# A change to a kernel

A Trainium2 kernel in raw Bass. Each change is traced through the code before it is run; then its result is given, and at the end why.

## The inputs

From the reference program:

~~~python
kernel_name = 'mk_early_fusion_d1_tok_img1024_r4_b3f18a'
~~~

The reference program's inputs, by name, type and shape:

~~~text
x: float32 [32, 3, 224, 224]
txt: float32 [32, 77, 256]
L0_tok_W: float32 [768, 256]
L0_tok_bias: float32 [256]
L0_tok_ln1_g: float32 [768]
L0_tok_ln1_b: float32 [768]
L0_tok_ln2_g: float32 [256]
L0_tok_ln2_b: float32 [256]
L0_attn_w_in: float32 [512, 256]
L0_attn_b_in: float32 [512]
L0_attn_A: float32 [256, 64]
L0_attn_Bm: float32 [256, 64]
L0_attn_Cm: float32 [256, 64]
L0_attn_Dv: float32 [256]
L0_attn_w_out: float32 [256, 256]
L0_attn_b_out: float32 [256]
L0_attn_g_norm: float32 [256]
L0_ffn_w_gate: int32 [768, 256]
L0_ffn_w_up: int32 [768, 256]
L0_ffn_w_down: int32 [256, 768]
~~~

## The kernel

This version passes the check below. Parts that the changes do not touch are left out, as marked.

~~~python
import numpy as np
import concourse.bass as bass
from concourse import mybir
from contextlib import ExitStack
FP32 = mybir.dt.float32
FP16 = mybir.dt.float16
INT32 = mybir.dt.int32
BF16 = mybir.dt.bfloat16
ACT = mybir.ActivationFunctionType
ALU = mybir.AluOpType
B = 32
CH, IMG, PATCH = 3, 224, 16
ROW = IMG // PATCH
NTXT = 77
L = ROW * ROW + NTXT
D, S, HID = 256, 64, 768
DB = D // 128
HB = HID // 128
STEPS = ROW // 2
TOK = B * STEPS
PT = TOK // 2
IMG_GROUPS = ROW
GROUPS = -(-L // ROW)
LAST = L - (GROUPS - 1) * ROW
LAST_STEPS = (LAST + 1) // 2
EARLY = 4
CHUNKS = 8
DL = 16
CW = DL * B
SLOTS = STEPS * CHUNKS
RG = 4
READ_AT = 2
NU = 4
KF = CH * PATCH * PATCH // 128
RAWP = CH * B
X_SCALE, B_SCALE = 16.0, 64.0
U_SCALE = X_SCALE * B_SCALE
EPS = 1e-5
RMS_EPS = 1e-6
DEQUANT = 1.0 / 127.0
EXACT = 256.0
ACT_SCALE = 2.0 ** -6
C_ID, C_AVG, C_HI, C_LO, C_D0, C_D1, C_READ = 0, 128, 224, 225, 226, 227, 228
C_COLS = C_READ + STEPS * 2 * 32
def span(first, end):
    return tuple(range(first, end))
PLANS = {
    "image": dict(
        shrink=(3, 3, 4, 5, 6, 6, 8, 8), turn=(9, 10, 12, 12, 13, 14, 15, 16), attend=(16, 16), average=(23, 26),
        embed=(19, 20, 21, 22, 22, 23, 24, 27, 27, 28, 28, 32), turn_fx=(30, 33),
        ffn_gate=(35, 38, 42, 45, 48, 50), ffn_up=(37, 40, 43, 46, 49, 51), turn_xa=(39,),
        project=(41, 41, 43, 49), finish=(8, 11), raw_patch=(9, 9, 10, 11, 15, 15, 16, 17, 18, 19, 20, 21, 22, 23),
        raw_means=(23,), raw_deviation=(27,), raw_variance=(29,), attn_bias=(20,), res_stats=(24,),
        res_variance=(27,), res_shift=(29,), fx_low_part=(35, 36), tok_stats=(29, 35), tok_shift=(32, 42),
        ln_stats=(37,), ln_shift=(39,), raw_shift=(38,), x_low_part=(43,), silu=(52,),
        ffn_silu=(38, 42, 45, 48, 51, 53), ffn_product=(40, 42, 46, 49, 51, 53), y_copy=(3,),
        xT_copy=(10, 10, 11, 12, 13, 14, 15, 16), fx_apply=(25, 25, 27, 27), fxT_copy=(31, 33),
        tok_normalise=(31, 40), ln_apply=(38,), xaT_copy=(39,), x_copy=(41,), gate_copy=(49,),
        ffn_tanh=(36, 39, 43, 46, 49, 51), act_high_part=(41, 43, 47, 48, 53, 53),
        normalise=(43, 44, 46, 47, 50, 53, 54)),
    "text": dict(
        shrink=(1, 2, 3, 4, 5, 6, 7, 8), attend=(16, 16), turn_fx=(31, 31), ffn_gate=(35, 38, 41, 43, 47, 50),
        ffn_up=(36, 39, 42, 45, 48, 51), turn_xa=(15,), project=(17, 19, 34, 34), finish=(6, 12), attn_bias=(20,),
        res_stats=(23,), res_variance=(27,), res_shift=(28,), fx_low_part=(34, 37), ln_stats=(11,), ln_shift=(12,),
        x_low_part=(32,), silu=(38,), ffn_silu=(38, 41, 44, 48, 50, 53), ffn_product=(39, 42, 45, 49, 51, 54),
        y_copy=(3,), fx_apply=(28, 28, 29, 29), fxT_copy=(31, 31), ln_apply=(11,), xaT_copy=(16,), x_copy=(23,),
        gate_copy=(34,), ffn_tanh=(35, 38, 41, 44, 47, 50), act_high_part=(38, 41, 46, 49, 50, 54)),
    "last": dict(
        shrink=(1, 2, 3, 3, 5, 6, 8, 9), attend=(17, 17), turn_fx=(30, 30), ffn_gate=(33, 37, 40, 43, 46, 50),
        ffn_up=(35, 37, 41, 44, 47, 50), finish=(8, 13), attn_bias=(20,), res_stats=(26,), res_variance=(27,),
        res_shift=(28,), fx_low_part=(35, 35), ffn_silu=(38, 40, 44, 48, 51, 54),
        ffn_product=(39, 42, 45, 48, 51, 54), y_copy=(3,), fx_apply=(27, 27, 28, 28), fxT_copy=(30, 30),
        ffn_tanh=(35, 41, 41, 45, 48, 51), act_high_part=(41, 44, 47, 50, 52, 54)),
    "first": dict(
        turn=(0, 1, 2, 3, 4, 5, 6, 7), average=(14, 18), embed=(9, 10, 11, 12, 13, 14, 15, 16, 17, 18, 19, 20),
        turn_xa=(24,), project=(24, 24, 34, 35),
        raw_patch=(10, 10, 10, 10, 10, 10, 10, 10, 10, 10, 10, 10, 10, 10), raw_means=(10,), raw_deviation=(17,),
        raw_variance=(19,), tok_stats=(15, 22), tok_shift=(16, 23), ln_stats=(18,), ln_shift=(18,),
        raw_shift=(24,), x_low_part=(25,), silu=(35,), xT_copy=(1, 2, 3, 4, 5, 6, 8, 8), tok_normalise=(16, 24),
        ln_apply=(19,), xaT_copy=(22,), x_copy=(24,), gate_copy=(34,), normalise=(26, 26, 26, 26, 30, 30, 30),
        ffn_turn=(21, 21, 21, 26, 27, 28, 29, 30, 31, 32, 33), count_large=(43,), flag_large=(41,),
        ffn_even=(21, 22, 27, 29, 31, 33), ffn_odd=(22, 27, 29, 31, 33)),
    "second": dict(
        turn=(5, 5, 6, 7, 8, 9, 10, 11), average=(25, 27), embed=(12, 13, 14, 15, 17, 17, 18, 19, 20, 21, 22, 23),
        turn_xa=(32,), project=(34, 34, 40, 44), raw_patch=(8, 9, 10, 11, 12, 13, 13, 14, 15, 16, 17, 18, 19, 20),
        raw_means=(23,), raw_deviation=(29,), raw_variance=(30,), tok_stats=(21, 27), tok_shift=(23, 31),
        ln_stats=(29,), ln_shift=(32,), raw_shift=(34,), x_low_part=(40,), silu=(46,),
        xT_copy=(5, 6, 7, 8, 9, 10, 11, 12), tok_normalise=(21, 30), ln_apply=(31,), xaT_copy=(32,), x_copy=(35,),
        gate_copy=(42,), normalise=(36, 40, 42, 43, 47, 49, 51)),
}
POOL_ORDER = {
    "image": (
        ("gating", 0), ("residual", 0), ("res_rsqrt", 0), ("token_rsqrt", 0), ("raw_rsqrt", 0), ("token_tiles", 0),
        ("token_rsqrt", 1), ("ln_rsqrt", 0), ("token_tiles", 1), ("act_low_part", 0), ("act_low_part", 1),
        ("normalise", 0), ("act_low_part", 2), ("skip_term", 0), ("normalise", 1), ("normalise", 2),
        ("normalise", 3), ("normalise", 4), ("act_low_part", 3), ("act_low_part", 4), ("normalise", 5),
        ("normalise", 6), ("act_low_part", 5)),
    "text": (
        ("ln_rsqrt", 0), ("gating", 0), ("residual", 0), ("res_rsqrt", 0), ("skip_term", 0), ("act_low_part", 0),
        ("act_low_part", 1), ("act_low_part", 2), ("act_low_part", 3), ("act_low_part", 4), ("act_low_part", 5)),
    "last": (
        ("gating", 0), ("residual", 0), ("res_rsqrt", 0), ("skip_term", 0), ("act_low_part", 0),
        ("act_low_part", 1), ("act_low_part", 2), ("act_low_part", 3), ("act_low_part", 4), ("act_low_part", 5)),
    "first": (
        ("token_rsqrt", 0), ("token_tiles", 0), ("ln_rsqrt", 0), ("token_rsqrt", 1), ("raw_rsqrt", 0),
        ("token_tiles", 1), ("normalise", 0), ("normalise", 1), ("normalise", 2), ("normalise", 3),
        ("normalise", 4), ("normalise", 5), ("normalise", 6), ("skip_term", 0)),
    "second": (
        ("token_rsqrt", 0), ("token_tiles", 0), ("ln_rsqrt", 0), ("token_rsqrt", 1), ("raw_rsqrt", 0),
        ("token_tiles", 1), ("normalise", 0), ("normalise", 1), ("normalise", 2), ("normalise", 3),
        ("normalise", 4), ("normalise", 5), ("skip_term", 0), ("normalise", 6)),
}
def kind_of(i, image, pre):
    if isinstance(i, int) and i == 0:
        return "first"
    if isinstance(i, int) and i == 1:
        return "second"
    return "image" if image else "text" if pre else "last"
def parts_at(plan, name, slot):
    return [n for n, at in enumerate(plan.get(name, ())) if at == slot]
def constant_table():
    t = np.zeros((128, C_COLS), np.float32)
    p = np.arange(128)
    t[:, C_ID:C_ID + 128] = np.eye(128)
    for a in range(RAWP):
        for c in range(CH):
            t[a, C_AVG + c * B + a % B] = 1.0 / CH
    t[:, C_HI] = (p // 2) % 2 == 0
    t[:, C_LO] = (p // 2) % 2 == 1
    t[:, C_D0] = (p // 4) % 2 == 0
    t[:, C_D1] = (p // 4) % 2 == 1
    for tau in range(STEPS):
        for k in range(2):
            t[p, C_READ + (tau * 2 + k) * 32 + 4 * tau + 2 * (p // S) + k] = 1.0
    return t
def build(nc, x, txt, W, tok_bias, ln1_g, ln1_b, ln2_g, ln2_b, w_in, b_in, A, Bm, Cm, Dv, w_out, b_out,
          g_norm, w_gate, w_up, w_down, consts, out):
    scan_scr = nc.dram_tensor("scan_scr", [D, 4, TOK], FP16).ap()
    gate_scr = nc.dram_tensor("gate_scr", [GROUPS, 128, 2, DB * TOK], FP32).ap()
    tok_scr = nc.dram_tensor("tok_scr", [GROUPS, PT, 4, D], FP32).ap()
    y_scr = nc.dram_tensor("y_scr", [4, DL, STEPS, 2, DB * B], FP32).ap()
    ctx = ExitStack()
    with ctx:
        def sb(name, shape, dt=FP32):
            return ctx.enter_context(nc.sbuf_tensor(name, shape, dt))
        def sem(name):
            return ctx.enter_context(nc.semaphore(name))
        cst = sb("cst", [128, C_COLS])
        ident = cst[:, C_ID:C_ID + 128]
        tok_w = sb("tok_w", [128, KF, D])
        in_w = sb("in_w", [128, DB, 2 * D])
        out_w = sb("out_w", [128, DB, D])
        gate_w = sb("gate_w", [128, DB, HID])
        up_w = sb("up_w", [128, DB, HID])
        down_w = sb("down_w", [128, HB, D])
        large = sb("large", [128, 8])
        large_flag = sb("large_flag", [1, 1], INT32)
        rows = sb("rows", [PT, 4, D])
        cols = sb("cols", [128, 4 * DB])
        a_col = sb("a_col", [128, CHUNKS * DL])
        b_st = sb("b_st", [128, CHUNKS, 2 * S], FP16)
        read_st = sb("read_st", [128, STEPS, 2, 32])
        half_th = sb("half_th", [128, 1])
        h = sb("h", [128, CHUNKS, CW])
        x_diag = sb("x_diag", [128, CHUNKS, DL, TOK], FP16)
        y_fx = sb("y_fx", [128, 2 * CW])
        y_sb = y_fx[:, 0:CW]
        raw = sb("raw", [RAWP, PATCH, ROW, PATCH])
        rawn = sb("rawn", [RAWP, ROW, PATCH * PATCH])
        raw_st = sb("raw_st", [RAWP, ROW, 6])
        raw_mv = sb("raw_mv", [RAWP, ROW, 2])
        raw_s = sb("raw_s", [RAWP, 7, ROW])
        xT_act = sb("xT_act", [128, KF * 2 * TOK])
        xT = xT_act[:, :].rearrange("p (f a t) -> p f a t", f=KF, a=2)
        act_hi, act_lo = (xT_act[:, n * HB * 2 * PT:(n + 1) * HB * 2 * PT].bitcast(FP16)
                          .rearrange("p (k t) -> p k t", k=HB) for n in range(2))
        tok = sb("tok", [PT, 4, D])
        tok_st = sb("tok_st", [PT, 4, 6])
        tok_mv = sb("tok_mv", [PT, 4, 2])
        tok_s = sb("tok_s", [PT, 3, 4])
        ln_st = sb("ln_st", [PT, 2, 6])
        ln_mv = sb("ln_mv", [PT, 2, 2])
        ln_s = sb("ln_s", [PT, 3, 2])
        xa = sb("xa", [PT, 2, D])
        xaT = sb("xaT", [128, DB, TOK])
        xf = sb("xf", [128, DB, TOK])
        x_hi = sb("x_hi", [128, DB, TOK], FP16)
        x_lo = sb("x_lo", [128, DB, TOK], FP16)
        gf = sb("gf", [128, DB, TOK])
        gth = sb("gth", [128, DB, TOK])
        gate_o = sb("gate_o", [128, 2, DB, TOK])
        yT = sb("yT", [128, STEPS, DB, B])
        gate_fx = sb("gate_fx", [128, 2 * DB * TOK])
        gate_i = gate_fx[:, :].rearrange("p (a k t) -> p a k t", a=2, k=DB)
        fx_hi, fx_lo = (gate_fx[:, n * DB * TOK:(n + 1) * DB * TOK].bitcast(FP16)
                        .rearrange("p (j t) -> p j t", j=DB) for n in range(2))
        zT = sb("zT", [128, DB, TOK])
        attn = sb("attn", [PT, 2, D])
        res = sb("res", [PT, 4, D])
        res_st = sb("res_st", [PT, 4, 6])
        res_mv = sb("res_mv", [PT, 4, 2])
        res_s = sb("res_s", [PT, 3, 4])
        fx = y_fx[0:PT, :].rearrange("p (k d) -> p k d", k=4)
        fxT = sb("fxT", [128, DB, 4 * PT])
        fth = sb("fth", [128, 4 * PT])
        fsg = sb("fsg", [128, 4 * PT])
        act = sb("act", [128, HB, 4 * PT])
        U = [ctx.enter_context(nc.psum_tensor(f"U{n}", [128, CW], FP32)) for n in range(NU)]
        Y = ctx.enter_context(nc.psum_tensor("Y", [128, CW], FP32))
        P = [ctx.enter_context(nc.psum_tensor(f"P{n}", [128, 512], FP32)) for n in range(3)]
        stage = x_diag[:, :, :, :].rearrange("p c l t -> p (c l t)").bitcast(FP32)
        STAGED = 4608
        WORDS = CHUNKS * DL * TOK // 2
        def staged(at, n):
            return stage[:, at:at + n]
        w_in_r = staged(0, 4 * D).rearrange("p (k d) -> p k d", k=4)
        w_out_r = staged(1024, 2 * D).rearrange("p (k d) -> p k d", k=2)
        a_r = staged(1536, 2 * S)
        c_r = staged(1664, 2 * S)
        b_r = staged(1792, CHUNKS * S).rearrange("p (c s) -> p c s", c=CHUNKS)
        b_d = staged(2304, CHUNKS * S).rearrange("p (c s) -> p c s", c=CHUNKS)
        b_t = staged(2816, CHUNKS * S).rearrange("p (c s) -> p c s", c=CHUNKS)
        b_h = staged(3328, CHUNKS * S // 2).bitcast(FP16).rearrange("p (c s) -> p c s", c=CHUNKS)
        g1 = staged(3584, KF)
        b1 = staged(3592, KF)
        ones = staged(3600, 128)
        b1_rep = staged(3728, KF * PT).rearrange("p (k t) -> p k t", k=KF)
        c_dup = staged(4400, 2 * S)
        c_sum = staged(4528, 1)
        act_w = act[:, :, :].rearrange("p k t -> p (k t)")
        ffn_r = [(act_w[:, 0:6 * D], w_gate, 0, 6), (act_w[:, 6 * D:10 * D], w_up, 0, 4), (gate_fx[:, 0:2 * D], w_up, 4, 2),
                 (y_fx[:, 0:HID], w_down, 0, 1), (fxT[:, :, :].rearrange("p j t -> p (j t)")[:, 0:HID], w_down, 1, 1)]
        def ffn_block(w, k, j):
            for where, m, k0, n in ffn_r:
                if m is w and k0 <= k < k0 + n:
                    at = (k - k0) * w.shape[1] + j * 128
                    return where[:, at:at + 128]
        s_cst = sem("s_cst")
        s_ld = sem("s_ld")
        s_int = sem("s_int")
        s_half = sem("s_half")
        s_rep = sem("s_rep")
        s_flt = sem("s_flt")
        s_max = sem("s_max")
        s_flag = sem("s_flag")
        s_ffn_tr = sem("s_ffn_tr")
        s_ffn_even = sem("s_ffn_even")
        s_ffn_odd = sem("s_ffn_odd")
        s_free = sem("s_free")
        s_row = sem("s_row")
        s_sum = sem("s_sum")
        s_own = sem("s_own")
        s_bias = sem("s_bias")
        s_csum = sem("s_csum")
        s_large = sem("s_large")
        s_tr = sem("s_tr")
        s_ev = sem("s_ev")
        s_zero = sem("s_zero")
        s_bits = sem("s_bits")
        raw_in = sem("raw_in")
        turns = []
        for j in range(DB):
            turns.append(([w_in_r[:, k, j * 128:j * 128 + 128] for k in range(4)], in_w[:, j, :], cols[:, 6 + j:7 + j]))
            turns.append(([w_out_r[:, k, j * 128:j * 128 + 128] for k in range(2)], out_w[:, j, :], 0.5))
        turns.append(([a_r], a_col[:, :], U_SCALE))
        ffn_turns = []
        for w, dst in ((w_gate, gate_w), (w_up, up_w)):
            for j in range(DB):
                for k0, k1 in ((0, 4), (4, HB)):
                    ffn_turns.append(([ffn_block(w, k, j) for k in range(k0, k1)], dst[:, j, k0 * 128:k1 * 128]))
        for j in range(0, HB, 2):
            ffn_turns.append(([ffn_block(w_down, k, jj) for jj in (j, j + 1) for k in range(DB)],
                              down_w[:, j:j + 2, :].rearrange("p j d -> p (j d)")))
        def setup_sync(sp):
            def load(dst, src, **slow):
                sp.dma_start(dst, src, **slow).then_inc(s_ld, 16)
            sp.dma_start(raw[:, :, :, :], raw_rows(x, 0)).then_inc(raw_in, 16)
            sp.dma_start(cst[:, :], consts).then_inc(s_cst, 16)
            load(tok_w[:, :, :], W.rearrange("(h k c) e -> k h c e", h=2, c=CH))
            load(g1, ln1_g.rearrange("(h k c) -> k h c", h=2, c=CH))
            load(b1, ln1_b.rearrange("(h k c) -> k h c", h=2, c=CH))
            load(w_in_r, w_in.rearrange("(k p) d -> p k d", p=128))
            load(w_out_r, w_out.rearrange("(k p) d -> p k d", p=128))
            load(a_r, A.rearrange("(p two) s -> p (two s)", two=2))
            load(c_r, Cm.rearrange("(p two) s -> p (two s)", two=2))
            for q in range(4):
                load(b_r[q:128:4, :, :], Bm.rearrange("(c r) s -> r c s", c=CHUNKS))
            for n, v in enumerate((tok_bias, ln2_g, ln2_b, b_out)):
                load(rows[:, n, :], v.rearrange("(a d) -> a d", a=1).to_broadcast([PT, D]))
            load(cols[:, 0:4], b_in.rearrange("(k p) -> p k", p=128), allow_slow_non_contiguous=True)
            load(cols[:, 4:6], Dv.rearrange("(k p) -> p k", p=128), allow_slow_non_contiguous=True)
            load(cols[:, 6:8], g_norm.rearrange("(k p) -> p k", p=128), allow_slow_non_contiguous=True)
            for where, w, k0, n in ffn_r:
                sp.dma_start(where.bitcast(INT32).rearrange("p (k d) -> p k d", k=n),
                             w.rearrange("(k p) d -> p k d", p=128)[:, k0:k0 + n, :]).then_inc(s_int, 16)
        LOADS = 7 + 4 + 4 + 3
        def setup_vector(dve):
            count = [0]
            def own(ins):
                count[0] += 1
                ins.then_inc(s_own, 1)
            dve.memset(half_th[:, :], -0.5).then_inc(s_half, 1)
            vector_body(dve, -1, **AHEAD)
            dve.wait_ge(s_cst, 16)
            dve.wait_ge(s_ld, 16 * LOADS)
            own(dve.memset(ones, 1.0))
            own(dve.tensor_scalar(b_h, b_r, B_SCALE, None, ALU.mult))
            own(dve.tensor_tensor(c_dup[:, 0:S], c_r[:, 0:S], c_r[:, S:2 * S], ALU.add))
            own(dve.tensor_tensor(c_dup[:, S:2 * S], c_r[:, 0:S], c_r[:, S:2 * S], ALU.add))
            dve.wait_ge(s_own, count[0])
            for f in range(KF):
                last = dve.tensor_scalar(b1_rep[:, f, :], ones[:, 0:PT], b1[:, f:f + 1], None, ALU.mult)
            last.then_inc(s_rep, 1)
            own(dve.scalar_tensor_tensor(b_d, b_r, B_SCALE, b_h, ALU.mult, ALU.subtract))
            own(dve.tensor_scalar(b_t, b_h, cst[:, C_HI:C_HI + 1], None, ALU.mult))
            dve.wait_ge(s_own, count[0])
            own(dve.scalar_tensor_tensor(b_d, b_d, cst[:, C_LO:C_LO + 1], b_t, ALU.mult, ALU.add))
            dve.wait_ge(s_own, count[0])
            for d2, c in ((0, C_D0), (1, C_D1)):
                own(dve.tensor_scalar(b_st[:, :, d2 * S:d2 * S + S], b_d, cst[:, c:c + 1], None, ALU.mult))
            dve.wait_ge(s_bias, 1)
            dve.tensor_tensor(rows[:, 0, :], P[2][0:PT, 0:D], rows[:, 0, :], ALU.add).then_inc(s_row, 1)
            for f in range(KF):
                own(dve.tensor_scalar(tok_w[:, f, :], tok_w[:, f, :], g1[:, f:f + 1], None, ALU.mult))
            dve.wait_ge(s_csum, 1)
            dve.tensor_copy(c_sum, P[2][:, 0:1]).then_inc(s_sum, 1)
            dve.wait_ge(s_sum, 1)
            own(dve.tensor_scalar(read_st[:, :, :, :], cst[:, C_READ:C_COLS].rearrange("p (t k m) -> p t k m", k=2, m=32),
                                  c_sum, None, ALU.mult))
            dve.wait_ge(s_own, count[0])
            dve.wait_ge(s_ev, len(turns))
            dve.sem_inc(s_free, 1)
            dve.memset(stage[:, 0:STAGED // 2].bitcast(INT32), 0)
        def setup_gpsimd(gp):
            gp.memset(h[:, :, :].rearrange("p c n -> p (c n)").bitcast(INT32), 0).then_inc(s_zero, 1)
            gp.memset(stage[:, STAGED:WORDS].bitcast(INT32), 0)
            gp.wait_ge(s_half, 1)
            gpsimd_body(gp, -1, **AHEAD)
            gp.wait_ge(s_free, 1)
            gp.memset(stage[:, STAGED // 2:STAGED].bitcast(INT32), 0)
        def setup_tensor(pe):
            pe.wait_ge(s_cst, 16)
            pe.wait_ge(s_zero, 1)
            for n in range(NU - 1):
                pe.matmul(U[n][:, :], ident, h[:, 0, :], start=True, stop=True).then_inc(s_bits, 1)
            tensor_body(pe, -1, general=False, **AHEAD)
# ... lines 347 to 351 left out
            pe.matmul(P[2][:, 0:1], c_dup, ones[:, 0:1], start=True, stop=True).then_inc(s_csum, 1)
            for n, (blocks, _, _) in enumerate(turns):
                if n == 0:
                    pe.wait_ge(raw_small, 5)
# ... lines 356 to 373 left out
        def ffn_turn(pe, n):
            blocks, _ = ffn_turns[n]
            if n == 0:
                pe.wait_ge(s_flt, len(ffn_r))
            if n >= 2 and n % 2 == 0:
                pe.wait_ge(s_ffn_even, n // 2)
            if n >= 2 and n % 2 == 1:
                pe.wait_ge(s_ffn_odd, n // 2)
            for k, src in enumerate(blocks):
                mm = pe.transpose((Y, U[NU - 1])[n % 2][:, k * 128:k * 128 + 128], src, ident)
            mm.then_inc(s_ffn_tr, 1)
        def ffn_even(sc, n):
            blocks, dst = ffn_turns[2 * n]
            sc.wait_ge(s_ffn_tr, 2 * n + 1)
            sc.activation(dst, Y[:, 0:128 * len(blocks)], ACT.Copy).then_inc(s_ffn_even, 1)
        def ffn_odd(dve, n):
            blocks, dst = ffn_turns[2 * n + 1]
            dve.wait_ge(s_ffn_tr, 2 * n + 2)
            dve.tensor_copy(dst, U[NU - 1][:, 0:128 * len(blocks)]).then_inc(s_ffn_odd, 1)
        def count_large(pe):
            pe.wait_ge(s_max, len(ffn_r) + 3)
            pe.wait_ge(s_ffn_even, (len(ffn_turns) + 1) // 2)
            pe.matmul(Y[0:1, 0:1], large[:, 6:7], large[:, 7:8], start=True, stop=True).then_inc(s_large, 1)
            pe.wait_ge(s_ffn_odd, len(ffn_turns) // 2)
            pe.matmul(U[NU - 1][:, :], ident, h[:, 0, :], start=True, stop=True).then_inc(s_bits, 1)
        def flag_large(dve):
            dve.wait_ge(s_large, 1)
            dve.tensor_scalar(large_flag[:, :], Y[0:1, 0:1], 0.5, None, ALU.is_gt).then_inc(s_flag, 1)
        def setup_scalar(sc):
            scalar_body(sc, -1, **AHEAD)
            for n, (blocks, dst, scale) in enumerate(turns):
                sc.wait_ge(s_tr, n + 1)
                sc.activation(dst, P[n % 2][:, 0:128 * len(blocks)], ACT.Copy, scale=scale).then_inc(s_ev, 1)
# ... lines 407 to 419 left out
        tok_g = sem("tok_g")
        tok_done = sem("tok_done")
        txt_in = sem("txt_in")
        ln_small = sem("ln_small")
        ln_rstd = sem("ln_rstd")
        xa_done = sem("xa_done")
        xa_ps = sem("xa_ps")
        xaT_done = sem("xaT_done")
        proj_ps = sem("proj_ps")
        xf_done = sem("xf_done")
        x_hi_done = sem("x_hi_done")
        x_lo_done = sem("x_lo_done")
        gf_done = sem("gf_done")
        gth_done = sem("gth_done")
        gate_done = sem("gate_done")
        scan_wr = sem("scan_wr")
        gate_wr = sem("gate_wr")
        tok_wr = sem("tok_wr")
        diag_early = sem("diag_early")
        diag_late = sem("diag_late")
        grown = sem("grown")
        driven = sem("driven")
        squashed = sem("squashed")
        y_ps = sem("y_ps")
        y_out = sem("y_out")
        y_wr = sem("y_wr")
        y_ld = sem("y_ld")
        gate_ld = sem("gate_ld")
        res_ld = sem("res_ld")
        z_sum = sem("z_sum")
        z_done = sem("z_done")
        attn_ps = sem("attn_ps")
        attn_done = sem("attn_done")
        res_done = sem("res_done")
        res_small = sem("res_small")
        res_rstd = sem("res_rstd")
        fx_done = sem("fx_done")
        fx_ps = sem("fx_ps")
        fxT_done = sem("fxT_done")
        fx_lo_done = sem("fx_lo_done")
        ffn_g_ps = sem("ffn_g_ps")
        ffn_u_ps = sem("ffn_u_ps")
        fth_done = sem("fth_done")
        fsg_done = sem("fsg_done")
        act_done = sem("act_done")
        act_hi_done = sem("act_hi_done")
        act_lo_done = sem("act_lo_done")
        down_ps = sem("down_ps")
        out_done = sem("out_done")
        stored = sem("stored")
        passed = sem("passed")
        def due(count):
            return not (isinstance(count, int) and count <= 0)
        def bank_of(slot):
            return slot % NU
        def bank_user(slot):
            if slot >= NU:
                return slot - NU
            return max(n for n in range(SLOTS) if bank_of(n) == bank_of(slot)) - SLOTS
        def halves(t):
            return t.rearrange("b (t two) d -> two b t d", two=2)
        def sync_body(sp, i, image, ahead, pre, scan, post, down, steps, last_pre=False, last_down=False):
            r, g, s, q, d = i + 1, i, i - 1, i - 2, i - 3
            if ahead:
                sp.wait_ge(norm_even, r * STEPS)
                sp.sem_inc(passed, 1)
                sp.wait_ge(norm_odd, r * STEPS)
                sp.sem_inc(passed, 1)
                sp.dma_start(raw[:, :, :, :], raw_rows(x, r)).then_inc(raw_in, 16)
            if post:
                sp.wait_ge(y_out, q + 1)
                sp.sem_inc(passed, 1)
                if due(q * 32):
                    sp.wait_ge(y_ld, q * 32)
                    sp.sem_inc(passed, 1)
                for c4 in range(4):
                    sp.dma_start(y_scr[c4].rearrange("l t two (k b) -> (t two k) l b", b=B),
                                 y_sb[c4 * 32:c4 * 32 + 4 * STEPS, :].rearrange("p (l b) -> p l b", b=B)).then_inc(y_wr, 16)
                sp.wait_ge(gate_wr, (q + 1) * 16)
                sp.sem_inc(passed, 1)
                if due(q * HB):
                    sp.wait_ge(ffn_u_ps, q * HB)
                    sp.sem_inc(passed, 1)
                sp.dma_start(gate_fx[:, :].rearrange("p (a n) -> p a n", a=2), gate_scr[q]).then_inc(gate_ld, 16)
            if pre and not image:
                sp.wait_ge(tok_wr, g * 16)
                sp.sem_inc(passed, 1)
                sp.wait_ge(xa_done, g * 2)
                sp.sem_inc(passed, 1)
                t0 = (g - IMG_GROUPS) * ROW
                if last_pre:
                    for n in range(LAST):
                        for hf in range(2):
                            sp.dma_start(tok[n // 2:n // 2 + 15 * STEPS + 1:STEPS, (n % 2) * 2 + hf, :],
                                         txt[hf * 16:hf * 16 + 16, t0 + n, :]).then_inc(txt_in, 16)
                else:
                    src = halves(txt[:, bass.ds(t0, ROW), :])
                    for par in range(2):
                        for hf in range(2):
                            sp.dma_start(tok[:, par * 2 + hf, :], src[par][hf * 16:hf * 16 + 16]).then_inc(txt_in, 16)
            if post:
                sp.wait_ge(y_wr, (q + 1) * 64)
                sp.sem_inc(passed, 1)
                for d2 in range(2):
                    sp.dma_start(yT[d2:127 + d2:2, :, :, :].rearrange("p t k b -> p t (k b)"),
                                 y_scr[:, :, :, d2, :].rearrange("c l t n -> (c l) t n")).then_inc(y_ld, 16)
            if down:
                for pair in range(2):
                    sp.wait_ge(out_done, d * 2 + pair + 1)
                    sp.sem_inc(passed, 1)
                    for hf in range(2):
                        k = pair * 2 + hf
                        if last_down:
                            for n in range(pair, LAST, 2):
                                sp.dma_start(out[hf * 16:hf * 16 + 16, d * ROW + n, :],
                                             res[n // 2:n // 2 + 15 * STEPS + 1:STEPS, k, :]).then_inc(stored, 16)
                        else:
                            dst = halves(out[:, bass.ds(d * ROW, ROW), :])
                            sp.dma_start(dst[pair][hf * 16:hf * 16 + 16], res[:, k, :]).then_inc(stored, 16)
            if post:
                if due(q * 64):
                    sp.wait_ge(stored, q * 64)
                    sp.sem_inc(passed, 1)
                sp.wait_ge(tok_wr, (q + 1) * 16)
                sp.sem_inc(passed, 1)
                sp.dma_start(res[:, :, :], tok_scr[q]).then_inc(res_ld, 16)
            if scan and steps > EARLY:
                sp.wait_ge(scan_wr, (s + 1) * 64)
                sp.sem_inc(passed, 1)
                if due(s * SLOTS):
                    sp.wait_ge(driven, s * SLOTS)
                    sp.sem_inc(passed, 1)
                load_diag(sp, EARLY, STEPS, diag_late)
            if pre:
                if image:
                    sp.wait_ge(tok_done, (g + 1) * 2)
                    sp.sem_inc(passed, 1)
                elif last_pre:
                    sp.wait_ge(txt_in, (g - IMG_GROUPS) * 64 + LAST * 2 * 16)
                    sp.sem_inc(passed, 1)
                else:
                    sp.wait_ge(txt_in, (g - IMG_GROUPS + 1) * 64)
                    sp.sem_inc(passed, 1)
                sp.dma_start(tok_scr[g], tok[:, :, :]).then_inc(tok_wr, 16)
                if due(g * 256):
                    sp.wait_ge(diag_early, g * 256)
                    sp.sem_inc(passed, 1)
                    sp.wait_ge(diag_late, g * 256)
                    sp.sem_inc(passed, 1)
                for xpart, (part, done) in enumerate(((x_hi, x_hi_done), (x_lo, x_lo_done))):
                    sp.wait_ge(done, g + 1)
                    sp.sem_inc(passed, 1)
                    for bpart in range(2):
                        sp.dma_start(scan_scr.rearrange("(k p) r t -> r p k t", k=DB)[bpart * 2 + xpart],
                                     part[:, :, :]).then_inc(scan_wr, 16)
                sp.wait_ge(scan_wr, (g + 1) * 64)
                sp.sem_inc(passed, 1)
                if scan:
                    sp.wait_ge(driven, s * SLOTS + EARLY * CHUNKS)
                    sp.sem_inc(passed, 1)
                load_diag(sp, 0, EARLY, diag_early)
                sp.wait_ge(gate_done, (g + 1) * 3)
                sp.sem_inc(passed, 1)
                sp.dma_start(gate_scr[g], gate_o[:, :, :, :].rearrange("p a k t -> p a (k t)")).then_inc(gate_wr, 16)
        def load_diag(sp, t0, t1, done):
            for l in range(DL):
                sp.dma_start(x_diag[l * 8:l * 8 + 8, :, l, t0 * B:t1 * B],
                             scan_scr.rearrange("(c l two) r t -> l (two r) c t", c=CHUNKS, two=2)[l][:, :, t0 * B:t1 * B])\
                    .then_inc(done, 16)
        def vector_body(dve, i, image, ahead, pre, scan, post, down, steps):
            r, g, s, q, d = i + 1, i, i - 1, i - 2, i - 3
            plan = PLANS[kind_of(i, image, pre)]
            def grow(slot):
                t, c = divmod(slot, CHUNKS)
                if due(s * SLOTS + bank_user(slot) + 1):
                    dve.wait_ge(squashed, s * SLOTS + bank_user(slot) + 1)
                dve.tensor_tensor(U[bank_of(slot)][:, :].rearrange("p (l b) -> p l b", b=B),
                                  h[:, c, :].rearrange("p (l b) -> p l b", b=B),
                                  a_col[:, c * DL:c * DL + DL].unsqueeze(2).to_broadcast([128, DL, B]),
                                  ALU.mult).then_inc(grown, 1)
            def raw_patch(w):
                dve.wait_ge(raw_in, (r + 1) * 16)
                dve.bn_stats(raw_st[:, w, :], raw[:, :, w, :]).then_inc(raw_stats, 1)
            def raw_means():
                dve.wait_ge(raw_stats, (r + 1) * ROW)
                dve.sem_inc(passed, 1)
                for w in range(ROW):
                    dve.bn_aggr(raw_mv[:, w, :], raw_st[:, w, :]).then_inc(raw_aggr, 1)
            def raw_deviation():
                dve.wait_ge(avg_ps, r * 2 + 1)
                dve.tensor_copy(raw_s[:, 0, :], P[0][0:RAWP, 0:ROW]).then_inc(raw_small, 1)
                dve.wait_ge(raw_small, r * 6 + 1)
                dve.tensor_tensor(raw_s[:, 1, :], raw_mv[:, :, 0], raw_s[:, 0, :], ALU.subtract).then_inc(raw_small, 1)
                dve.wait_ge(raw_small, r * 6 + 2)
                dve.tensor_tensor(raw_s[:, 2, :], raw_s[:, 1, :], raw_s[:, 1, :], ALU.mult).then_inc(raw_small, 1)
                dve.wait_ge(raw_small, r * 6 + 3)
                dve.tensor_tensor(raw_s[:, 3, :], raw_mv[:, :, 1], raw_s[:, 2, :], ALU.add).then_inc(raw_small, 1)
            def raw_variance():
                dve.wait_ge(avg_ps, r * 2 + 2)
                dve.tensor_scalar(raw_s[:, 4, :], P[0][0:RAWP, 0:ROW], EPS, None, ALU.add).then_inc(raw_small, 1)
            def raw_shift():
                dve.wait_ge(raw_rstd, r + 1)
                dve.scalar_tensor_tensor(raw_s[:, 6, :], raw_s[:, 0, :], -1.0, raw_s[:, 5, :], ALU.mult, ALU.mult)\
                    .then_inc(raw_small, 1)
            def tok_stats(pair):
                n = g * 16 + pair * 8
                dve.wait_ge(tok_ps, g * 2 + pair + 1)
                if pair == 0:
                    if due(g * 16):
                        dve.wait_ge(tok_wr, g * 16)
                for k in range(2):
                    dve.tensor_tensor(tok[:, pair * 2 + k, :], P[2 - pair][0:PT, k * D:k * D + D], rows[:, 0, :], ALU.add)\
                        .then_inc(tok_small, 1)
                for k in range(2):
                    dve.wait_ge(tok_small, n + 1 + k)
                    dve.bn_stats(tok_st[:, pair * 2 + k, :], tok[:, pair * 2 + k, :]).then_inc(tok_small, 1)
                dve.wait_ge(tok_small, n + 4)
                dve.sem_inc(passed, 1)
                for k in range(2):
                    dve.bn_aggr(tok_mv[:, pair * 2 + k, :], tok_st[:, pair * 2 + k, :]).then_inc(tok_small, 1)
                dve.wait_ge(tok_small, n + 6)
                dve.tensor_scalar(tok_s[:, 0, pair * 2:pair * 2 + 2], tok_mv[:, pair * 2:pair * 2 + 2, 1], EPS, None,
                                  ALU.add).then_inc(tok_small, 1)
            def tok_shift(pair):
                dve.wait_ge(tok_rstd, g * 2 + pair + 1)
                dve.scalar_tensor_tensor(tok_s[:, 2, pair * 2:pair * 2 + 2], tok_mv[:, pair * 2:pair * 2 + 2, 0], -1.0,
                                         tok_s[:, 1, pair * 2:pair * 2 + 2], ALU.mult, ALU.mult).then_inc(tok_small, 1)
            def ln_stats():
                if image:
                    dve.wait_ge(tok_done, g * 2 + 1)
                else:
                    dve.wait_ge(txt_in, txt_count)
                for k in range(2):
                    dve.bn_stats(ln_st[:, k, :], tok[:, k, :]).then_inc(ln_small, 1)
                dve.wait_ge(ln_small, g * 6 + 2)
                dve.sem_inc(passed, 1)
                for k in range(2):
                    dve.bn_aggr(ln_mv[:, k, :], ln_st[:, k, :]).then_inc(ln_small, 1)
                dve.wait_ge(ln_small, g * 6 + 4)
                dve.tensor_scalar(ln_s[:, 0, :], ln_mv[:, :, 1], 1.0 + RMS_EPS, EPS * RMS_EPS, ALU.mult, ALU.add)\
                    .then_inc(ln_small, 1)
            def ln_shift():
                dve.wait_ge(ln_rstd, g + 1)
                dve.scalar_tensor_tensor(ln_s[:, 2, :], ln_mv[:, :, 0], -1.0, ln_s[:, 1, :], ALU.mult, ALU.mult)\
                    .then_inc(ln_small, 1)
            def x_low_part():
                dve.wait_ge(x_hi_done, g + 1)
                if due(g * 64):
                    dve.wait_ge(scan_wr, g * 64)
                dve.scalar_tensor_tensor(x_lo[:, :, :], xf[:, :, :], X_SCALE, x_hi[:, :, :], ALU.mult, ALU.subtract)\
                    .then_inc(x_lo_done, 1)
            def silu():
                dve.wait_ge(gth_done, g + 1)
                if due(g * 16):
                    dve.wait_ge(gate_wr, g * 16)
                dve.scalar_tensor_tensor(gate_o[:, 1, :, :], gth[:, :, :], 1.0, gf[:, :, :], ALU.add, ALU.mult)\
                    .then_inc(gate_done, 1)
            def attn_bias():
                dve.wait_ge(attn_ps, q + 1)
                if due(q):
                    dve.wait_ge(res_done, q)
                dve.tensor_tensor(attn[:, :, :], P[0][0:PT, :].rearrange("p (k d) -> p k d", k=2),
                                  rows[:, 3, :].unsqueeze(1).to_broadcast([PT, 2, D]), ALU.add).then_inc(attn_done, 1)
            def res_stats():
                dve.wait_ge(res_done, q + 1)
                for k in range(4):
                    dve.bn_stats(res_st[:, k, :], res[:, k, :]).then_inc(res_small, 1)
            def res_variance():
                dve.wait_ge(res_small, q * 10 + 4)
                dve.sem_inc(passed, 1)
                for k in range(4):
                    dve.bn_aggr(res_mv[:, k, :], res_st[:, k, :]).then_inc(res_small, 1)
                dve.wait_ge(res_small, q * 10 + 8)
                dve.tensor_scalar(res_s[:, 0, :], res_mv[:, :, 1], EPS, None, ALU.add).then_inc(res_small, 1)
            def res_shift():
                dve.wait_ge(res_rstd, q + 1)
                dve.scalar_tensor_tensor(res_s[:, 2, :], res_mv[:, :, 0], -1.0, res_s[:, 1, :], ALU.mult, ALU.mult)\
                    .then_inc(res_small, 1)
            def ffn_silu(k):
                dve.wait_ge(fth_done, q * HB + k + 1)
                if due(q * HB + k):
                    dve.wait_ge(act_done, q * HB + k)
                dve.scalar_tensor_tensor(fsg[:, :], fth[:, :], 1.0, P[0][:, 0:4 * PT], ALU.add, ALU.mult)\
                    .then_inc(fsg_done, 1)
            def ffn_product(k):
                dve.wait_ge(ffn_u_ps, q * HB + k + 1)
                dve.wait_ge(fsg_done, q * HB + k + 1)
                dve.scalar_tensor_tensor(act[:, k, :], fsg[:, :], ACT_SCALE * 0.5 * DEQUANT * DEQUANT, P[1][:, 0:4 * PT],
                                         ALU.mult, ALU.mult).then_inc(act_done, 1)
            def fx_low_part(j):
                dve.wait_ge(fxT_done, q * 4 + 2 * j + 2)
                dve.tensor_tensor(fx_lo[:, j, :], fxT[:, j, :], fx_hi[:, j, :], ALU.subtract).then_inc(fx_lo_done, 1)
            def finish(pair):
                dve.wait_ge(down_ps, d * 2 + pair + 1)
                dve.scalar_tensor_tensor(res[:, pair * 2:pair * 2 + 2, :],
                                         P[pair][0:PT, :].rearrange("p (k d) -> p k d", k=2), DEQUANT / ACT_SCALE,
                                         res[:, pair * 2:pair * 2 + 2, :], ALU.mult, ALU.add).then_inc(out_done, 1)
            txt_count = ((g - IMG_GROUPS) * 64 + LAST * 2 * 16 if isinstance(g, int) and g == GROUPS - 1
                         else (g - IMG_GROUPS + 1) * 64)
            for slot in range(SLOTS):
                if scan and slot < steps * CHUNKS:
                    grow(slot)
                for k in parts_at(plan, "ffn_odd", slot):
# ... lines 723 to 769 left out
        def scalar_body(sc, i, image, ahead, pre, scan, post, down, steps):
            r, g, s, q, d = i + 1, i, i - 1, i - 2, i - 3
            plan = PLANS[kind_of(i, image, pre)]
            def squash(slot):
                t, c = divmod(slot, CHUNKS)
                sc.wait_ge(driven, s * SLOTS + slot + 1)
                sc.activation(h[:, c, :], U[bank_of(slot)][:, :], ACT.Tanh, scale=1.0 / U_SCALE).then_inc(squashed, 1)
            def y_copy():
                sc.wait_ge(y_ps, q + 1)
                if due(q * 64):
                    sc.wait_ge(y_wr, q * 64)
                sc.activation(y_sb, Y[:, :], ACT.Copy).then_inc(y_out, 1)
            def normalise(t):
                w = 2 * t
                sc.wait_ge(raw_small, (r + 1) * 6)
                sc.activation(rawn[:, w, :].rearrange("p (y x) -> p y x", x=PATCH), raw[:, :, w, :], ACT.Identity, scale=raw_s[:, 5, w:w + 1],
                              bias=raw_s[:, 6, w:w + 1]).then_inc(norm_even, 1)
            def xT_copy(n):
                hf, par, t0, nt = turn_part(n)
                sc.wait_ge(turned_ps, g * 8 + n + 1)
                sc.activation(
                    xT[:, hf * CH:hf * CH + CH, par, :].rearrange("p c (b t) -> p t c b", t=STEPS)[:, t0:t0 + nt],
                    P[turn_bank(n)][:, 0:nt * RAWP].rearrange("p (t c b) -> p t c b", c=CH, b=B),
                    ACT.Copy).then_inc(xT_done, 1)
            def tok_normalise(pair):
                sc.wait_ge(tok_small, g * 16 + pair * 8 + 8)
                for k in range(pair * 2, pair * 2 + 2):
                    sc.activation(tok[:, k, :], tok[:, k, :], ACT.Identity, scale=tok_s[:, 1, k:k + 1],
                                  bias=tok_s[:, 2, k:k + 1]).then_inc(tok_norm, 1)
            def ln_apply():
                sc.wait_ge(ln_small, (g + 1) * 6)
                for k in range(2):
                    sc.activation(xa[:, k, :], tok[:, k, :], ACT.Identity, scale=ln_s[:, 1, k:k + 1],
                                  bias=ln_s[:, 2, k:k + 1]).then_inc(xa_done, 1)
            def xaT_copy():
                sc.wait_ge(xa_ps, g + 1)
                sc.activation(xaT[:, :, :], P[2][:, 0:2 * TOK].rearrange("p (j t) -> p j t", j=DB),
                              ACT.Copy).then_inc(xaT_done, 1)
            def bank_in_step_order(k):
                return P[2][:, k * TOK:k * TOK + TOK].rearrange("p (b t) -> p t b", t=STEPS)
# ... lines 810 to 822 left out
            def gate_copy():
                sc.wait_ge(proj_ps, g * 2 + 2)
                for k in range(DB):
                    sc.activation(gf[:, k, :].rearrange("p (t b) -> p t b", b=B), bank_in_step_order(k),
                                  ACT.Identity, bias=cols[:, 2 + k:3 + k]).then_inc(gf_done, 1)
                sc.wait_ge(gf_done, (g + 1) * 2)
                sc.activation(gth[:, :, :], gf[:, :, :], ACT.Tanh, scale=0.5).then_inc(gth_done, 1)
            def fx_apply(k):
                sc.wait_ge(res_small, (q + 1) * 10)
                sc.activation(fx[:, k, :], res[:, k, :], ACT.Identity, scale=res_s[:, 1, k:k + 1],
                              bias=res_s[:, 2, k:k + 1]).then_inc(fx_done, 1)
            def fxT_copy(j):
                sc.wait_ge(fx_ps, q * 2 + j + 1)
                sc.activation(fxT[:, j, :], P[2 * j][:, 0:4 * PT], ACT.Copy).then_inc(fxT_done, 1)
                sc.activation(fx_hi[:, j, :], P[2 * j][:, 0:4 * PT], ACT.Copy).then_inc(fxT_done, 1)
            def ffn_tanh(k):
                sc.wait_ge(ffn_g_ps, q * HB + k + 1)
                if due(q * HB + k):
                    sc.wait_ge(fsg_done, q * HB + k)
                sc.activation(fth[:, :], P[0][:, 0:4 * PT], ACT.Tanh, scale=0.5 * DEQUANT).then_inc(fth_done, 1)
            def act_high_part(k):
                sc.wait_ge(act_done, q * HB + k + 1)
                sc.activation(act_hi[:, k, :], act[:, k, :], ACT.Copy).then_inc(act_hi_done, 1)
            for slot in range(SLOTS):
                if scan and slot < steps * CHUNKS:
                    squash(slot)
                for k in parts_at(plan, "ffn_even", slot):
# ... lines 850 to 878 left out
        def gpsimd_body(gp, i, image, ahead, pre, scan, post, down, steps):
            r, g, s, q, d = i + 1, i, i - 1, i - 2, i - 3
            def rsqrt(dst, src, parts, n):
                return gp.tensor_tensor(dst, src, half_th[0:parts, :].to_broadcast([parts, n]), ALU.pow)
            def ln_rsqrt():
                gp.wait_ge(ln_small, g * 6 + 5)
                rsqrt(ln_s[:, 1, :], ln_s[:, 0, :], PT, 2).then_inc(ln_rstd, 1)
            def gating():
                gp.wait_ge(y_ld, (q + 1) * 32)
                gp.wait_ge(gate_ld, (q + 1) * 16)
                y = yT[:, :, :, :].rearrange("p t k b -> p k t b")
                gp.tensor_tensor(y, y, gate_i[:, 0, :, :].rearrange("p k (t b) -> p k t b", b=B), ALU.add).then_inc(z_sum, 1)
                gp.wait_ge(z_sum, q + 1)
                if due(q):
                    gp.wait_ge(attn_ps, q)
                gp.tensor_tensor(zT[:, :, :].rearrange("p k (b t) -> p k t b", t=STEPS),
                                 y, gate_i[:, 1, :, :].rearrange("p k (t b) -> p k t b", b=B), ALU.mult).then_inc(z_done, 1)
            def residual():
                gp.wait_ge(res_ld, (q + 1) * 16)
                gp.wait_ge(attn_done, q + 1)
                both = res[:, :, :].rearrange("p (a k) d -> p a (k d)", a=2)
                gp.tensor_tensor(both, both, attn[:, :, :].rearrange("p k d -> p (k d)").unsqueeze(1)
                                 .to_broadcast([PT, 2, 2 * D]), ALU.add).then_inc(res_done, 1)
            def res_rsqrt():
                gp.wait_ge(res_small, q * 10 + 9)
                rsqrt(res_s[:, 1, :], res_s[:, 0, :], PT, 4).then_inc(res_rstd, 1)
            def raw_rsqrt():
                gp.wait_ge(raw_small, r * 6 + 5)
                rsqrt(raw_s[:, 5, :], raw_s[:, 4, :], RAWP, ROW).then_inc(raw_rstd, 1)
            def normalise(t):
                w = 2 * t + 1
                if t == 0:
                    gp.wait_ge(raw_small, r * 6 + 6)
                    gp.sem_inc(passed, 1)
                gp.tensor_scalar(rawn[:, w, :].rearrange("p (y x) -> p y x", x=PATCH), raw[:, :, w, :],
                                 raw_s[:, 5, w:w + 1], raw_s[:, 6, w:w + 1], ALU.mult, ALU.add).then_inc(norm_odd, 1)
            def token_rsqrt(pair):
                gp.wait_ge(tok_small, g * 16 + pair * 8 + 7)
                rsqrt(tok_s[:, 1, pair * 2:pair * 2 + 2], tok_s[:, 0, pair * 2:pair * 2 + 2], PT, 2).then_inc(tok_rstd, 1)
            def token_tiles(pair):
                two = tok[:, pair * 2:pair * 2 + 2, :]
                gp.wait_ge(tok_norm, g * 4 + pair * 2 + 2)
                gp.tensor_tensor(two, two, rows[:, 1, :].unsqueeze(1).to_broadcast([PT, 2, D]), ALU.mult)\
                    .then_inc(tok_g, 1)
                gp.wait_ge(tok_g, g * 2 + pair + 1)
                gp.tensor_tensor(two, two, rows[:, 2, :].unsqueeze(1).to_broadcast([PT, 2, D]), ALU.add)\
                    .then_inc(tok_done, 1)
            def act_low_part(k):
                gp.wait_ge(act_hi_done, q * HB + k + 1)
                gp.tensor_tensor(act_lo[:, k, :], act[:, k, :], act_hi[:, k, :], ALU.subtract).then_inc(act_lo_done, 1)
            def skip_term():
                gp.wait_ge(xf_done, (g + 1) * 2)
                if due(g * 16):
                    gp.wait_ge(gate_wr, g * 16)
                gp.sem_inc(passed, 1)
                for k in range(DB):
                    gp.tensor_scalar(gate_o[:, 0, k, :], xf[:, k, :], cols[:, 4 + k:5 + k], None, ALU.mult)\
                        .then_inc(gate_done, 1)
# ... lines 937 to 957 left out
        def turn_part(n):
            hf, par, late = n // 4, (n // 2) % 2, n % 2
            return hf, par, 4 * late, 3 if late else 4
        def turn_bank(n):
            return (2, 1, 0)[n % 3]
        def whole_part(w):
            return w.bitcast(BF16)[:, 1::2]
        def tensor_body(pe, i, image, ahead, pre, scan, post, down, steps, general):
            r, g, s, q, d = i + 1, i, i - 1, i - 2, i - 3
            plan = PLANS[kind_of(i, image, pre)]
            slots = steps * CHUNKS
            def drive(slot):
                t, c = divmod(slot, CHUNKS)
                if slot == 0:
                    pe.wait_ge(diag_early, (s + 1) * 256)
                if slot == EARLY * CHUNKS:
                    pe.wait_ge(diag_late, (s + 1) * 256)
                pe.wait_ge(grown, s * SLOTS + slot + 1)
                pe.matmul(U[bank_of(slot)][:, :], b_st[:, c, :], x_diag[:, c, :, t * B:t * B + B],
                          start=False, stop=True, skip_group_check=True).then_inc(driven, 1)
            def read_group(j, s, steps):
                t, half = divmod(j, 2)
                pe.wait_ge(squashed, s * SLOTS + (j + 1) * RG)
                if j == 0 and due(s):
                    pe.wait_ge(y_out, s)
                for c4 in range(RG):
                    mm = pe.matmul(Y[c4 * 32:c4 * 32 + 32, :], read_st[:, t, half, :], h[:, half * RG + c4, :],
                                   start=(j == 0), stop=(t == steps - 1), skip_group_check=True)
                if j == steps * 2 - 1:
                    mm.then_inc(y_ps, 1)
# ... lines 988 to 1018 left out
            def embed(k, f0):
                if f0 == 0 and k == 0:
                    pe.wait_ge(xT_done, (g + 1) * 8)
                for f in range(f0, f0 + 2):
                    mm = pe.matmul(P[2 - k // 2][0:PT, (k % 2) * D:(k % 2) * D + D],
                                   xT[:, f, k // 2, (k % 2) * PT:(k % 2) * PT + PT], tok_w[:, f, :],
                                   start=(f == 0), stop=(f == KF - 1))
                if f0 == KF - 2 and k % 2:
                    mm.then_inc(tok_ps, 1)
# ... lines 1028 to 1157 left out
        IMAGE = dict(image=True, ahead=True, pre=True, scan=True, post=True, down=True, steps=STEPS)
        TEXT = dict(IMAGE, image=False, ahead=False)
        AHEAD = dict(IMAGE, pre=False, scan=False, post=False, down=False)
        HEAD = [dict(IMAGE, scan=False, post=False, down=False), dict(IMAGE, post=False, down=False),
                dict(IMAGE, down=False)]
        LAST_IMAGE = dict(IMAGE, ahead=False)
        TAIL = [dict(TEXT, pre=False, steps=LAST_STEPS), dict(TEXT, pre=False, scan=False),
# ... lines 1165 to 1190 left out
            def _(sp):
                setup_sync(sp)
            @block.vector
            def _(dve):
                setup_vector(dve)
            @block.scalar
            def _(sc):
                setup_scalar(sc)
            @block.gpsimd
            def _(gp):
                setup_gpsimd(gp)
            @block.tensor
            def _(pe):
                setup_tensor(pe)
        with nc.Block() as block:
            @block.sync
            def _(sp):
                sync_bodies(sp)
            @block.vector
            def _(dve):
                ffn_setup_vector(dve)
                vector_body(dve, 0, **HEAD[0])
                dve.wait_ge(s_bits, NU)
                bodies(dve, vector_body)
            @block.scalar
            def _(sc):
                scalar_body(sc, 0, **HEAD[0])
                bodies(sc, scalar_body)
            @block.gpsimd
            def _(gp):
                gpsimd_body(gp, 0, **HEAD[0])
                bodies(gp, gpsimd_body)
            @block.tensor
            def _(pe):
                tensor_body(pe, 0, general=False, **HEAD[0])
                pe.wait_ge(s_flag, 1)
                flag = pe.value_load(large_flag[:, :], min_val=0, max_val=1)
                with pe.If(flag > 0):
                    bodies(pe, tensor_body, general=True)
                with pe.Else():
                    bodies(pe, tensor_body, general=False)
def raw_rows(x, g):
    v = x.rearrange("b c (g y) w -> g c b (y w)", y=PATCH)
    return v[g]
_INS = ['x', 'txt', 'L0_tok_W', 'L0_tok_bias', 'L0_tok_ln1_g', 'L0_tok_ln1_b', 'L0_tok_ln2_g', 'L0_tok_ln2_b',
        'L0_attn_w_in', 'L0_attn_b_in', 'L0_attn_A', 'L0_attn_Bm', 'L0_attn_Cm', 'L0_attn_Dv', 'L0_attn_w_out',
        'L0_attn_b_out', 'L0_attn_g_norm', 'L0_ffn_w_gate', 'L0_ffn_w_up', 'L0_ffn_w_down']
def kernel(**inputs):
# ... lines 1239 to 1242 left out
    for name in _INS:
        a = np.ascontiguousarray(inputs[name])
        arrays[f"in_{name}"] = a
        args.append(nc.dram_tensor(f"in_{name}", a.shape, mybir.dt.from_np(a.dtype), kind="ExternalInput").ap())
    table = constant_table()
    arrays["constants"] = table
    args.append(nc.dram_tensor("constants", table.shape, FP32, kind="ExternalInput").ap())
    args.append(nc.dram_tensor("out", (B, L, D), FP32, kind="ExternalOutput").ap())
# ... lines 1251 to 1254 left out
~~~

## The check

Each version is built for the chip and then run in the instruction-level simulator with its race detector on. The run must end, and the outputs must be finite and agree with the reference within bounds. A version can fail by a data race, a semaphore race, a deadlock, NaN or inf, wrong values, a read of memory that it has not written, or a refusal by the build. The simulator fills memory that was never written with NaN and refuses most reads of bytes that still belong to an earlier tile.

## Change 1, to the kernel above

~~~diff
--- before.py
+++ after.py
@@ -30,7 +30,7 @@
 SLOTS = STEPS * CHUNKS
 RG = 4
 READ_AT = 2
-NU = 4
+NU = 3
 KF = CH * PATCH * PATCH // 128
 RAWP = CH * B
 X_SCALE, B_SCALE = 16.0, 64.0
@@ -157,7 +157,6 @@
         large_flag = sb("large_flag", [1, 1], INT32)
         rows = sb("rows", [PT, 4, D])
         cols = sb("cols", [128, 4 * DB])
-        a_col = sb("a_col", [128, CHUNKS * DL])
         b_st = sb("b_st", [128, CHUNKS, 2 * S], FP16)
         read_st = sb("read_st", [128, STEPS, 2, 32])
         half_th = sb("half_th", [128, 1])
@@ -207,6 +206,7 @@
         act = sb("act", [128, HB, 4 * PT])
         U = [ctx.enter_context(nc.psum_tensor(f"U{n}", [128, CW], FP32)) for n in range(NU)]
         Y = ctx.enter_context(nc.psum_tensor("Y", [128, CW], FP32))
+        a_col = ctx.enter_context(nc.psum_tensor("a_col", [128, 512], FP32))
         P = [ctx.enter_context(nc.psum_tensor(f"P{n}", [128, 512], FP32)) for n in range(3)]
         stage = x_diag[:, :, :, :].rearrange("p c l t -> p (c l t)").bitcast(FP32)
         STAGED = 4608
@@ -262,7 +262,7 @@
         for j in range(DB):
             turns.append(([w_in_r[:, k, j * 128:j * 128 + 128] for k in range(4)], in_w[:, j, :], cols[:, 6 + j:7 + j]))
             turns.append(([w_out_r[:, k, j * 128:j * 128 + 128] for k in range(2)], out_w[:, j, :], 0.5))
-        turns.append(([a_r], a_col[:, :], U_SCALE))
+        turns.append(([a_r], a_col[:, 0:CHUNKS * DL], U_SCALE))
         ffn_turns = []
         for w, dst in ((w_gate, gate_w), (w_up, up_w)):
             for j in range(DB):
~~~

### Trace

1. Hunks in order.
 - `NU` goes 4 to 3. This touches `bank_of`, `bank_user`, the list `U`, the setup `range(NU - 1)`, `U[NU - 1]` and `wait_ge(s_bits, NU)`.
 - The SBUF tensor `a_col` [128,128] goes away.
 - `a_col` becomes a PSUM tensor [128,512] FP32, placed between `Y` and `P`.
 - The last entry of `turns` writes `a_col[:, 0:CHUNKS * DL]`, columns 0 to 127.

2. PSUM space. U takes 3 banks, Y 1, a_col 1 and P 3. That is 8 banks of 2 KiB, exactly the 8 available. SBUF shrinks by 512 bytes per partition.

3. Operand rules for the new `a_col`. ScalarE writes it with `sc.activation(dst, P[n % 2]...)`, fp32 from PSUM to PSUM, which is legal. `grow` reads `h` (SBUF) and `a_col` (PSUM) and writes U. The Trainium skill's PSUM page allows a VectorE instruction one tensor input from PSUM, and there is one here. GpSimd and DMA do not name `a_col` in the printed lines.

4. Who writes `a_col` before the first read? The write is the last entry of `turns`, and it increments `s_ev`. `setup_vector` holds `dve.wait_ge(s_ev, len(turns))` before any grow. The highest column read is 7*16+15 = 127, all written. No later writer of that bank and no reader but VectorE's `grow` is printed, so no bank collision arises there.

5. Written-bits. Setup covers U[0] and U[1], giving 2 increments. `count_large` covers U[2] after the ffn turns, the third. DVE waits `s_bits` >= 3 before the scan bodies, so the count agrees. Each identity matmul spans all 512 columns and 128 partitions, so `drive` with start=False accumulates.

6. Bank rotation over SLOTS = 56. `bank_user(0)` = 54-56 = -2, `bank_user(1)` = -1, `bank_user(2)` = 53-56 = -3. For slot 3 the result is 0, for slot 29 it is 26, for slot 55 it is 52. Slot 0 of group s waits squashed >= 56s-1, which is slot 54 of the previous group. Reuse is protected. The recurrence through `h` (slot-8) is covered by slot-3 as well.

7. Does the tighter wait starve an in-order queue? ScalarE runs `squash(slot)` and then the slot's parts. VectorE runs `grow(slot)` first. A ScalarE part at slot u precedes `squash(u+1)`. VectorE needs `squash(x-3)` before it passes `grow(x)`. So a ScalarE part at u may depend on a VectorE part at x only if x <= u+3. With four banks the limit was u+4.

8. Image plan, ScalarE parts against what they wait for:
 - `xT_copy` 11 against `turn` 12: distance 1.
 - `tok_normalise` 31 and 40 against `tok_shift` 32 and 42: distances 1 and 2.
 - `ln_apply` 38 against `ln_shift` 39: distance 1.
 - `gate_copy` 49 against `project` 49: distance 0.
 - `fx_apply` 25 against `res_shift` 29: distance 4, beyond the new limit.

9. Following `fx_apply(0)` in body i=2 (q=0, s=1, HEAD[2] with scan and post on, kind "image"). It executes `sc.wait_ge(res_small, (q + 1) * 10)`, so 10. Increments come from `res_stats` (4), `res_variance` (4+1) and `res_shift` (1). Only 9 can arrive before `res_shift`, which the plan puts at slot 29.

10. VectorE's `grow(29)` waits squashed >= 56+26+1 = 83, the completion of `squash(26)`. ScalarE has done squashes 0 to 25 of this group, so the count stands at 56+26 = 82. It sits at the slot 25 part, in front of `squash(26)`. VectorE cannot reach `res_shift`, and ScalarE cannot reach `squash(26)`. The Trainium skill's PSUM page describes both queues as strict FIFO, so neither wait is passed. With four banks the same grow needed 82, which was met.

11. Could another increment close it? `res_small` is raised only in the three DVE functions printed, and `squashed` only in `squash`. The dispatch lines after `ffn_odd` are left out, but `grow(slot)` is printed at the head of the slot loop and ScalarE's `squash(slot)` likewise. In the text plan `fx_apply` 28 meets `res_shift` 28, and in the last plan 27 meets 28; both would be fine.

12. Weighing. Space, legality, initialisation, written-bits and bank reuse all close. The cycle `fx_apply(0)` -> `res_shift` -> `grow(29)` -> `squash(26)` -> `fx_apply(0)` is independent of timing and is met in the first image body with post work. The forecast is a deadlock.

Verdict before the run: it deadlocks (chance of passing: 3 in 100).

### Result

The version deadlocked.

~~~text
DeadlockException: Deadlock detected!
simulate(): machine quiescent with 50 timeline(s) still parked — deadlock:
  core 0 I-1564: parked on SemWait { wait: SyncWait { sync_type: semaphore, id: 158, ant_name: Some("squashed"), wait_mode: sem_ge_imm, wait_value: Some(83), wait_reg: None }, receive_overhead_ns: 7 }
  core 0 I-3470: parked on SemWait { wait: SyncWait { sync_type: semaphore, id: 170, ant_name: Some("res_small"), wait_mode: sem_ge_imm, wait_value: Some(10), wait_reg: None }, receive_overhead_ns: 8 }
[cut]
~~~

## Trying a fix

Steps 8 to 10 found it: VectorE is parked on `squashed` 83 in `grow(29)`, ScalarE on `res_small` 10 in `fx_apply(0)`; the rest is cut. `NU = 3` set it off. A repair must put `squash(26)` first; moving both slot-25 entries does so and leaves VectorE's order alone.

~~~diff
--- before.py
+++ after.py
@@ -55,5 +55,5 @@
         ln_stats=(37,), ln_shift=(39,), raw_shift=(38,), x_low_part=(43,), silu=(52,),
         ffn_silu=(38, 42, 45, 48, 51, 53), ffn_product=(40, 42, 46, 49, 51, 53), y_copy=(3,),
-        xT_copy=(10, 10, 11, 12, 13, 14, 15, 16), fx_apply=(25, 25, 27, 27), fxT_copy=(31, 33),
+        xT_copy=(10, 10, 11, 12, 13, 14, 15, 16), fx_apply=(26, 26, 27, 27), fxT_copy=(31, 33),
         tok_normalise=(31, 40), ln_apply=(38,), xaT_copy=(39,), x_copy=(41,), gate_copy=(49,),
         ffn_tanh=(36, 39, 43, 46, 49, 51), act_high_part=(41, 43, 47, 48, 53, 53),
~~~

With `squash(26)` ahead of `fx_apply(0)`, `squashed` reaches 83, so `grow(29)` and `res_shift` can run. `turn_fx` starts only at slot 30, and no count or memory total changes. The other printed distances are at most 2 while the scan runs; `average` 27 against `raw_deviation` 29 and `ffn_gate` 35 against `fx_low_part` 37 stay within 3. The remaining risk is a longer chain through left-out PE waits, judged small. Chance of passing: 88 in 100.

The patched version passed the check.

The run confirms that, with both slot-25 entries at 26, the three-bank version ends with right values; it was not run on a chip. The patch cures the cycle and keeps the whole change, giving up only the earlier place of `fx_apply(0)` and `fx_apply(1)` ahead of `squash(26)`. The distance to `res_shift` is now exactly the limit of 3. By the same rule `res_shift` at 28 would be another place to mend (not run), so a repair need not put `squash(26)` first. That `ffn_gate` waits for `fx_low_part`, and `average` for `raw_deviation`, was a guess at left-out lines.

## Why change 1 failed

The deciding rule comes from the code: a ScalarE part at slot u may need a VectorE part no later than u+NU. The same plan lines stood in the passing kernel, where a fourth bank allowed a distance of 4.

A chip would hang too, since the PSUM page calls the ScalarE and VectorE queues strict FIFO and the waits are the code's own (not run).

The trace in hindsight. Steps 7 to 10 decided it, and they hold: the limit u+3, the distance of 4 in the image plan, and the counts on both semaphores. Step 11 rested partly on left-out dispatch lines; the printed wait values bear out the placement it assumed. The deadlock left steps 4 to 6, on initialisation, written-bits and bank rotation, untested to the end of a run. The patched version keeps three banks and `a_col` in PSUM and passed, which agrees with them.

To carry over. When a change lowers the number of rotating banks in a hand-placed slot plan like this one, recompute for each ScalarE part that waits on a VectorE part whether the ScalarE part's slot plus the new bank count still reaches the VectorE part's slot.
